# A change to a kernel

A Trainium2 kernel in raw Bass. Each change is traced through the code before it is run; then its result is given, and at the end why.

## The inputs

From the reference program:

~~~python
kernel_name = 'mk_gps_d2_gnn_r16_a80ff8'
~~~

The reference program's inputs, by name, type and shape:

~~~text
x: float32 [6250, 256]
src: int32 [100000]
dst: int32 [100000]
edge_weight: float32 [100000]
L0_gnn_w1: float32 [256, 256]
L0_gnn_gamma1: float32 [256]
L0_gnn_beta1: float32 [256]
L0_gnn_w2: float32 [256, 256]
L0_gnn_eps_weight: float32 [1]
L0_gnn_gamma_h: float32 [256]
L0_gnn_beta_h: float32 [256]
L0_mix_wq: float32 [256, 256]
L0_mix_bq: float32 [256]
L0_mix_wk: float32 [256, 256]
L0_mix_bk: float32 [256]
L0_mix_wv: float32 [256, 256]
L0_mix_bv: float32 [256]
L0_mix_wo: float32 [256, 256]
L0_mix_bo: float32 [256]
L0_ffn_router_w: float32 [32, 256]
L0_ffn_router_b: float32 [32]
L0_ffn_W1: float32 [32, 256, 64]
L0_ffn_b1: float32 [32, 64]
L0_ffn_W2: float32 [32, 64, 256]
L0_ffn_b2: float32 [32, 256]
L1_gnn_W1: float32 [256, 256]
L1_gnn_b1: float32 [256]
L1_gnn_W2: float32 [256, 256]
L1_gnn_b2: float32 [256]
L1_mix_W_qk: float32 [2, 256, 256]
L1_mix_b_qk: float32 [2, 256]
L1_mix_W_v: float32 [256, 256]
L1_mix_b_v: float32 [256]
L1_mix_gamma: float32 [256]
L1_mix_beta: float32 [256]
L1_ffn_W_fx: float32 [256, 512]
L1_ffn_b_fx: float32 [512]
L1_ffn_W_x: float32 [256, 512]
L1_ffn_b_x: float32 [512]
L1_ffn_W_slice: float32 [64, 64]
L1_ffn_b_slice: float32 [64]
L1_ffn_W_q: float32 [64, 64]
L1_ffn_W_k: float32 [64, 64]
L1_ffn_W_v: float32 [64, 64]
L1_ffn_W_out: float32 [512, 256]
L1_ffn_b_out: float32 [256]
L1_ffn_temperature: float32 [1, 8, 1, 1]
~~~

## The kernel

This version passes the check below. Parts that the changes do not touch are left out, as marked.

~~~python
from contextlib import ExitStack
import concourse.bass as bass
from concourse import mybir
F32 = mybir.dt.float32
I32 = mybir.dt.int32
BF16 = mybir.dt.bfloat16
ALU = mybir.AluOpType
ACT = mybir.ActivationFunctionType
AX = mybir.AxisListType
N, E, D = 6250, 100000, 256
P = 128
C = D // P
# ... lines 13 to 21 left out
WIN = 128
# ... lines 23 to 26 left out
HEADS, EXPERTS, HID = 8, 32, 64
# ... lines 28 to 81 left out
def pe_turn(kit, eng, bank, src, tiles, done):
    for j, w in enumerate(tiles):
        for c in range(C):
            ins = eng.transpose(bank[:, c * BODY + j * P:c * BODY + j * P + w],
                                src[0:w, j, c * P:(c + 1) * P], kit.ident[0:w, 0:w])
# ... lines 87 to 157 left out
def stage_setup(nc, kit, a, d):
    k = kit
    with Stage(nc, kit) as st:
# ... lines 161 to 175 left out
        with nc.Block() as block:
# ... lines 177 to 212 left out
            def _(pool):
# ... lines 214 to 218 left out
                pool.memset(k.ident[:], 0.0).then_inc(idn, 1)
# ... lines 220 to 226 left out
                pool.affine_select(out=k.ident[:], in_=k.ident[:], compare_op=ALU.not_equal, fill=1.0, base=0,
# ... lines 228 to 238 left out
                pool.iota(k.iota_i[:], [[1, P]], base=0, channel_multiplier=0).then_inc(idn, 1)
# ... lines 240 to 249 left out
            def _(dve):
# ... lines 251 to 256 left out
                then(dve.tensor_copy(k.iota[:], k.iota_i[:]))
# ... lines 258 to 264 left out
                then(dve.tensor_scalar(okc[0:NG, 2:3], okc[0:NG, 1:2], float(WIN - 1), None, ALU.is_le))
# ... lines 266 to 294 left out
            def _(pe):
# ... lines 296 to 304 left out
                for x in (esrc, edst, rel, eew):
                    for u in range(0, GT, 4):
                        b = go()
                        for q in range(4):
                            ins = pe.transpose(b[:, q * NG:(q + 1) * NG], x[0:NG, (u + q) * P:(u + q + 1) * P], k.ident[0:NG, 0:NG])
                        ins.then_inc(tdone, 1)
                b = go()
                pe.transpose(b[0:1, 0:NG], okc[0:NG, 0:1], k.ident[0:NG, 0:NG]).then_inc(tdone, 1)
# ... lines 313 to 315 left out
                for x in (raw["L0_gnn_w1"], raw["L0_gnn_w2"]):
                    for c in range(C):
                        b = go()
                        for o in range(C):
                            ins = pe.transpose(b[:, o * P:(o + 1) * P], x[:, o, c * P:(c + 1) * P], k.ident[:])
                        ins.then_inc(tdone, 1)
                for c in range(C):
                    b = go()
                    pe.transpose(b[:, 0:EXPERTS], rraw[:, c * P:(c + 1) * P], k.ident[0:EXPERTS, 0:EXPERTS]).then_inc(tdone, 1)
# ... lines 325 to 375 left out
class LinearAttention:
# ... lines 377 to 419 left out
    def engine(self, sp=None, act=None, dve=None, pe=None):
# ... lines 421 to 518 left out
    def turn_A(self):
# ... lines 520 to 523 left out
        for c in range(C):
            for bank, o in ((2, 0), (5, 1)):
                pe.transpose(k.bank[bank][:, c * P:(c + 1) * P], self.A[:, c, o * P:(o + 1) * P], k.ident[:])
            ins = pe.transpose(k.bank[6][0:1, c * P:(c + 1) * P], self.A[:, c, D:D + 1], k.ident[:])
# ... lines 528 to 531 left out
        for bank, o in ((2, 0), (5, 1)):
# ... lines 533 to 639 left out
    def turn_back(self, v, _):
# ... lines 641 to 645 left out
        for j, w in enumerate(self.tiles(v)):
            for c in range(C):
                ins = pe.transpose(k.bank[6][0:w, j * D + c * P:j * D + (c + 1) * P], self.s[:, c, j * P:j * P + w], k.ident[:])
# ... lines 649 to 661 left out
class Between:
# ... lines 663 to 702 left out
    def engine(self, sp=None, act=None, dve=None, pe=None):
# ... lines 704 to 710 left out
        sp, j, u, before = self.e_sp, n % self.XN, n % self.KEYS, n - self.XN
# ... lines 712 to 784 left out
    def spread(self):
        pe, k = self.e_pe, self.k
        pe.wait_ge(self.mb_done, 1)
        for c in range(C):
            ins = pe.matmul(k.bank[4][:, c * P:(c + 1) * P], self.mb[:, c, :], k.ident[:], start=True, stop=True)
# ... lines 790 to 867 left out
    def turn_t(self, i, w):
        pe, k = self.e_pe, self.k
        wait(pe, self.t_done, i + 1)
        for c in range(C):
            ins = pe.transpose(k.bank[6][:, c * P:c * P + w], self.t[i % self.T][0:w, c * P:(c + 1) * P], k.ident[0:w, 0:w])
# ... lines 873 to 888 left out
    def turn_A(self):
# ... lines 890 to 892 left out
        for c in range(C):
            for o in range(C):
                ins = pe.transpose(k.bank[2 + o][:, c * P:(c + 1) * P], self.A[:, c, o * P:(o + 1) * P], k.ident[:])
# ... lines 896 to 945 left out
class Slices:
# ... lines 947 to 972 left out
    def engine(self, sp=None, act=None, dve=None, pe=None):
# ... lines 974 to 1008 left out
    def turn2(self, i, w):
# ... lines 1010 to 1013 left out
        for c in range(C):
            ins = pe.transpose(k.bank[2][:, c * P:c * P + w], self.xn[i % self.XN][0:w, c * P:(c + 1) * P], k.ident[0:w, 0:w])
# ... lines 1016 to 1021 left out
    def mix(self, i, w):
# ... lines 1023 to 1027 left out
        for c in range(C):
            ins = pe.matmul(k.bank[2][0:w, c * P:(c + 1) * P], self.h[i % 2][:, c, 0:w], k.ident[:], start=False, stop=(c == C - 1))
# ... lines 1030 to 1040 left out
        ins.then_inc(self.stat_done, 1)
        wait(dve, self.stat_done, i + 1)
        wait(dve, self.xn3_done, i)
        dve.bn_aggr(self.mv[0:w, :], self.stat[0:w, :, :].rearrange("p c s -> p (c s)")).then_inc(self.mv_done, 1)
    def root(self, i, w):
        act, k = self.e_act, self.k
        wait(act, self.mv_done, i + 1)
        wait(act, self.rs_done, i)
        act.activation(self.sd[0:w, :], self.mv[0:w, 1:2], ACT.Sqrt, bias=k.eps[0:w, :]).then_inc(self.sd_done, 1)
    def normalise(self, i, w):
        dve, x3, xn3 = self.e_dve, self.x3(i, w), self.xn3[i % self.LG]
        wait(dve, self.sd_done, i + 1)
        wait(dve, self.xn3_done, i)
        dve.reciprocal(self.rs[0:w, :], self.sd[0:w, :]).then_inc(self.rs_done, 1)
        wait(dve, self.rs_done, i + 1)
        wait(dve, self.summed, i - self.LG + 1)
        dve.tensor_scalar(xn3[0:w, :].rearrange("p (c n) -> p c n", c=C), x3, self.mv[0:w, 0:1], self.rs[0:w, :], ALU.subtract, ALU.mult).then_inc(self.xn3_done, 1)
    def turn3(self, i, w):
        pe, k = self.e_pe, self.k
        wait(pe, self.xn3_done, i + 1)
        for c in range(C):
            ins = pe.transpose(k.bank[2][:, c * P:c * P + w], self.xn3[i % self.LG][0:w, c * P:(c + 1) * P], k.ident[0:w, 0:w])
        ins.then_inc(self.turned3, 1)
    def copy_xnT3(self, i, w):
        act = self.e_act
        wait(act, self.turned3, i + 1)
        wait(act, self.lg_psum, i - 1)
        act.activation(self.xnT3[i % 2][:, :, 0:w], chunks(self.k.bank[2])[:, :, 0:w], ACT.Copy).then_inc(self.xnT3_done, 1)
    def logits(self, i, w):
        pe, k = self.e_pe, self.k
        wait(pe, self.xnT3_done, i + 1)
        wait(pe, self.lg_done, i)
        wait(pe, self.swT_done, i - 1)
        for c in range(C):
            ins = pe.matmul(k.bank[6][0:w, :], self.xnT3[i % 2][:, c, 0:w], k.wxs[:, c, :], start=(c == 0), stop=(c == C - 1))
        ins.then_inc(self.lg_psum, 1)
    def below_max(self, i, w):
        dve, k, lg, mx = self.e_dve, self.k, self.lg[i % self.LG], self.mx[i % 2]
        wait(dve, self.lg_psum, i + 1)
        wait(dve, self.summed, i - self.LG + 1)
        wait(dve, self.sw_turned, i - self.LG + 1)
        dve.tensor_tensor(lg[0:w, :], k.bank[6][0:w, :], k.bxs[0:w, :], ALU.add).then_inc(self.lg_done, 1)
        wait(dve, self.lg_done, i + 1)
        dve.tensor_reduce(mx[0:w, :], self.heads(lg, w), AX.X, ALU.max).then_inc(self.mx_done, 1)
        wait(dve, self.mx_done, i + 1)
        dve.tensor_tensor(self.heads(lg, w), self.heads(lg, w), self.over(mx, w), ALU.subtract).then_inc(self.sub_done, 1)
    def exp(self, i, w):
        act, lg = self.e_act, self.lg[i % self.LG]
        wait(act, self.sub_done, i + 1)
        act.activation(lg[0:w, :], lg[0:w, :], ACT.Exp).then_inc(self.e_done, 1)
    def weights(self, i, w):
        dve, lg = self.e_dve, self.lg[i % self.LG]
        wait(dve, self.e_done, i + 1)
        wait(dve, self.sw_done, i)
        dve.tensor_reduce(self.tot[0:w, :], self.heads(lg, w), AX.X, ALU.add).then_inc(self.tot_done, 1)
        wait(dve, self.tot_done, 2 * i + 1)
        dve.reciprocal(self.tot[0:w, :], self.tot[0:w, :]).then_inc(self.tot_done, 1)
        wait(dve, self.tot_done, 2 * i + 2)
        dve.tensor_tensor(self.heads(lg, w), self.heads(lg, w), self.over(self.tot, w), ALU.mult).then_inc(self.sw_done, 1)
    def sums(self, i, w):
        pe, k, lg = self.e_pe, self.k, self.lg[i % self.LG]
        wait(pe, self.sw_done, i + 1)
        last = i == NTILE - 1
        for q in range(HEADS * SLICES // P):
            sw = lg[0:w, q * P:(q + 1) * P]
            ins = pe.matmul(k.bank[3 + q // 2][:, q % 2 * D:(q % 2 + 1) * D], sw, self.xn3[i % self.LG][0:w, :], start=(i == 0 and q % 2 == 0), stop=last and q % 2 == 1)
        ins.then_inc(self.summed, 1)
    def turn_sw(self, i, w):
        pe, k, lg = self.e_pe, self.k, self.lg[i % self.LG]
        wait(pe, self.sw_done, i + 1)
        wait(pe, self.lg_done, min(i + 2, NTILE))
        for q in range(HEADS * SLICES // P):
            ins = pe.transpose(k.bank[6][:, q * P:q * P + w], lg[0:w, q * P:(q + 1) * P], k.ident[0:w, 0:w])
        ins.then_inc(self.sw_turned, 1)
    def copy_swT(self, i, w):
        act = self.e_act
        wait(act, self.sw_turned, i + 1)
        wait(act, self.stored[i % 2], 16 * (i // 2))
        for q in range(HEADS * SLICES // P):
            ins = act.activation(self.swT[i % 2][:, q, 0:w], self.k.bank[6][:, q * P:q * P + w], ACT.Copy, accum_out=self.k.norms[:, q, i:i + 1])
# ... lines 1121 to 1127 stand in the diff
        side = side_of(st, a, d)
        g = [st.sb(f"g{r}", [P, GT, GW]) for r in range(RING)]
        m = [st.sb(f"m{r}", [P, GT, P]) for r in range(ONEHOTS)]
        eq = [st.sb(f"eq{r}", [P, GT, P], BF16) for r in range(ONEHOTS)] if count else []
        s = [st.sb(f"s{h}", [P, SW]) for h in range(2)]
        drow = st.sb("drow", [P, P], I32)
        ndup = st.sb("ndup", [P, 1])
        sidx = st.sb("sidx", [P, 1], I32)
        gathered = [[st.pool_dma(f"gathered{r}_{h}") for h in range(2)] for r in range(RING)]
        m_done, multiplied, copied, window_turned, acc_added, ones_set = (
            st.sem(n) for n in ("m_done", "multiplied", "copied", "window_turned", "acc_added", "ones_set"))
        blank, cleared, row_loaded, dup_done, idx_done, weighted, row_done, scattered, at_loaded, at_turned = (
            st.sem(n) for n in ("blank", "cleared", "row_loaded", "dup_done", "idx_done", "weighted", "row_done", "scattered", "at_loaded", "at_turned"))
        gsp, gact, gpool, fetched = st.sem("gsp"), st.sem("gact"), st.sem("gpool"), st.pool_dma("fetched")
        NB = NG // 2
        ROUNDS = max(NB + 1, NTILE + side.longest)
        def at_step(steps, name, i):
            for fn, lag in steps.get(name, ()):
                if 0 <= i - lag < NTILE:
                    fn(i - lag, width(i - lag))
        def main_sp(sp):
            for i in range(NTILE):
                side.move(i, width(i))
        def main_pool(pool):
            for n in range(NG):
                for u in range(GT):
                    if u % 4 == 0:
                        wait(pool, multiplied, 2 * (n - RING) + u // 4 + 1)
                    t = n * GT + u
                    pool.indirect_dma_start(g[n % RING][:, u, 0:D], None, table, bass.IndirectOffsetOnAxis(ap=k.src_i[:, t:t + 1], axis=0)).then_inc(gathered[n % RING][u // 4], 16)
        def main_act(act):
            def copy(n):
                wait(act, multiplied, 2 * (n + 1))
                wait(act, window_turned, n - 1)
                act.activation(s[n % 2][:], k.bank[n % 2][:, 0:SW], ACT.Copy).then_inc(copied, 1)
            for i in range(ROUNDS):
                for slot in range(2 * GT):
                    if slot == 1 and 0 < i <= NB:
                        copy(2 * i - 1)
                    if slot == 9 and i < NB:
                        copy(2 * i)
                    at_step(side.act, slot, i)
        def main_dve(dve):
            def prepare(n):
                if n >= NG:
                    return
                r = n % ONEHOTS
                wait(dve, multiplied, 2 * (n - ONEHOTS + 1))
                for u in range(GT):
                    t = n * GT + u
                    if count:
                        dve.tensor_scalar(eq[r][:, u, :], k.iota[:], k.rel_f[:, t:t + 1], None, ALU.is_equal)
                    ins = dve.tensor_scalar(m[r][:, u, :], k.iota[:], k.rel_f[:, t:t + 1], k.ew_f[:, t:t + 1], ALU.is_equal, ALU.mult)
                ins.then_inc(m_done, 1)
            def finish(n):
                base = dve.value_load(k.base_i[0:1, n:n + 1], min_val=0, max_val=N)
                wait(dve, window_turned, n + 1)
                wait(dve, acc_added, n)
                if count:
                    to = k.dinv[0:2, bass.ds(base, WIN)]
                    dve.tensor_tensor(to, k.bank[7][0:2, D:D + WIN], to, ALU.add)
                at = k.accT[:, :, bass.ds(base, WIN)]
                dve.tensor_tensor(at, chunks(k.bank[7]), at, ALU.add).then_inc(acc_added, 1)
            if count:
                for r in range(RING):
                    ins = dve.memset(g[r][:, :, D:D + 1], 1.0)
                ins.then_inc(ones_set, 1)
            prepare(0)
            prepare(1)
            for i in range(ROUNDS):
                for h in range(2):
                    at_step(side.dve, (h, "a"), i)
                    prepare(2 * i + h + 2)
                    if 0 < 2 * i + h <= NG:
                        finish(2 * i + h - 1)
                        if side.follows and h == 0:
                            wait(dve, acc_added, 2 * i)
                    at_step(side.dve, (h, "b"), i)
        def main_pe(pe):
            def turn_window(n):
                wait(pe, copied, n + 1)
                wait(pe, acc_added, n)
                if count:
                    pe.transpose(k.bank[7][0:2, D:D + WIN], s[n % 2][:, D:SW], k.ident[:])
                for c in range(C):
                    ins = pe.transpose(k.bank[7][:, c * P:(c + 1) * P], s[n % 2][:, c * P:(c + 1) * P], k.ident[:])
                ins.then_inc(window_turned, 1)
            def tile(n, u):
                r, o, b = n % RING, n % ONEHOTS, k.bank[n % 2]
                if u == 0:
                    wait(pe, m_done, n + 1)
                    wait(pe, copied, n - 1)
                    if count:
                        wait(pe, ones_set, 1)
                if u % 4 == 0:
                    wait(pe, gathered[r][u // 4], 64 * (n // RING + 1))
                ins = pe.matmul(b[:, 0:GW], m[o][:, u, :], g[r][:, u, :], start=(u == 0), stop=(u == GT - 1 and not count))
                if count:
# ... lines 1226 to 1231 stand in the diff
                    if n < NG:
                        tile(n, slot % GT)
                    if slot % GT == 3 and 0 < n <= NG:
                        turn_window(n - 1)
                    at_step(side.pe, slot, i)
        def tiles_of_edges(eng, body):
            body(0)
            with eng.Fori(1, NET) as t:
                body(t)
        def tiles_of_nodes(eng, body):
            body(0)
            with eng.Fori(1, NTILE - 1) as t:
                body(t)
            body(NTILE - 1)
        gx = g[0][:, 0, 0:D]
        flat = lambda t: t[:].rearrange("p u d -> p (u d)")[:, 0:AW]
        gw, r = flat(g[1]), flat(g[2])
        ma, mb = m[0][:, 0, :], m[1][:, 0, :]
        gidx = st.sb("gidx", [P, 1], I32)
        def general_sp(sp):
            sp.wait_ge(blank, 1)
            for n in range(NTILE):
                sp.dma_start(d.acc[n * P:(n + 1) * P, :], r).then_inc(cleared, 16)
            def body(t):
                wait(sp, m_done, t, gsp)
                wait(sp, dup_done, 2 * t, gsp)
                sp.dma_start(drow[:], bass.AP(tensor=d.dst.tensor, offset=t * P, ap=[[0, P], [1, P]])).then_inc(row_loaded, 16)
            tiles_of_edges(sp, body)
            sp.wait_ge(scattered, 16 * NET)
            def back(t):
                wait(sp, acc_added, t, gsp)
                sp.dma_start(gw, tile_rows(d.acc, t, P)).then_inc(at_loaded, 16)
            tiles_of_nodes(sp, back)
        def general_pool(pool):
            pool.wait_ge(cleared, 16 * NTILE)
            def body(t):
                wait(pool, idx_done, t + 1, gpool)
                wait(pool, weighted, t, gpool)
                pool.indirect_dma_start(gx, None, table, bass.IndirectOffsetOnAxis(ap=gidx[:], axis=0)).then_inc(fetched, 16)
                wait(pool, row_done, t + 1, gpool)
                wait(pool, scattered, 16 * t, gpool)
                pool.indirect_dma_start(d.acc, bass.IndirectOffsetOnAxis(ap=sidx[:], axis=0), r, None,
                                        bounds_check=N - 1, oob_is_err=False, compute_op=ALU.add).then_inc(scattered, 16)
            tiles_of_edges(pool, body)
            pool.wait_ge(scattered, 16 * NET)
        def general_act(act):
            def body(t):
                wait(act, multiplied, t, gact)
                wait(act, fetched, 16 * (t + 1), gact)
                act.activation(gw[:, 0:D], gx, ACT.Copy, scale=k.ew_f[:, bass.ds(t, 1)])
                act.activation(gw[:, D:D + 1], k.ew_f[:, bass.ds(t, 1)], ACT.Copy)
                act.activation(gw[:, D + 1:AW], k.ones[:, 0:1], ACT.Copy).then_inc(weighted, 1)
            tiles_of_edges(act, body)
        def general_dve(dve):
            dve.memset(r, 0.0).then_inc(blank, 1)
            dve.wait_ge(cleared, 16 * NTILE)
            def body(t):
                wait(dve, weighted, t)
                dve.tensor_copy(gidx[:], k.src_i[:, bass.ds(t, 1)]).then_inc(idx_done, 1)
                wait(dve, multiplied, t)
                wait(dve, row_loaded, 16 * (t + 1))
                dve.tensor_scalar(ma, drow[:], k.dst_f[:, bass.ds(t, 1)], None, ALU.is_equal).then_inc(m_done, 1)
                wait(dve, dup_done, 2 * t)
                wait(dve, m_done, t + 1)
                dve.tensor_tensor(mb, ma, k.tri[:], ALU.mult).then_inc(dup_done, 1)
                wait(dve, dup_done, 2 * t + 1)
                wait(dve, row_done, t)
                dve.tensor_reduce(ndup[:], mb, AX.X, ALU.add).then_inc(dup_done, 1)
                wait(dve, dup_done, 2 * t + 2)
                wait(dve, scattered, 16 * t)
                dve.scalar_tensor_tensor(out=sidx[:], in0=ndup[:], scalar=FAR, in1=k.dst_f[:, bass.ds(t, 1)], op0=ALU.mult, op1=ALU.add)
                wait(dve, multiplied, t + 1)
                dve.tensor_copy(r, k.bank[0][:, 0:AW]).then_inc(row_done, 1)
            tiles_of_edges(dve, body)
            def back(t):
                w = width(t)
                wait(dve, at_turned, t + 1)
                wait(dve, acc_added, t)
                if count:
                    dve.tensor_copy(k.dinv[0:2, bass.ds(t * P, w)], k.bank[1][0:2, D:D + w])
# ... lines 1312 to 1318 left out
        def general_pe(pe):
# ... lines 1320 to 1325 left out
            def back(t):
                wait(pe, at_loaded, 16 * (t + 1))
                wait(pe, acc_added, t)
                if count:
                    pe.transpose(k.bank[1][0:2, D:D + P], gw[:, D:AW], k.ident[:])
                for c in range(C):
                    ins = pe.transpose(k.bank[1][:, c * P:(c + 1) * P], gw[:, c * P:(c + 1) * P], k.ident[:])
# ... lines 1333 to 1397 left out
def stage_gnn_first(nc, kit, a, d):
    k = kit
    with Stage(nc, kit) as st:
# ... lines 1401 to 1415 left out
        with nc.Block() as block:
# ... lines 1417 to 1454 left out
            def _(pe):
                for i in range(NBLK):
# ... lines 1457 to 1463 left out
                    if 0 <= h < HEADS:
                        wait(pe, wfirst, 16 * 6)
                        wait(pe, wxT_done, h)
                        for c in range(C):
                            ins = pe.transpose(k.bank[4][0:SDIM, c * P:(c + 1) * P], wx[:, c, h * SDIM:(h + 1) * SDIM], k.ident[:])
# ... lines 1469 to 1477 left out
                for c in range(C):
                    for o in range(C):
                        ins = pe.transpose(k.bank[7][:, c * D + o * P:c * D + (o + 1) * P], raw_q[:, o, c * P:(c + 1) * P], k.ident[:])
                ins.then_inc(q_turned, 1)
                wait(pe, raised, 6)
                pe.transpose(k.bank[6][:, 0:NTILE], degt[:, 0, :], k.ident[0:NTILE, 0:NTILE]).then_inc(wd_psum, 1)
# ... lines 1484 to 1622 left out
def stage_route(nc, kit, a, d):
    k = kit
    LASTT = NTILE - 1
    with Stage(nc, kit) as st:
# ... lines 1627 to 1633 left out
        with Stage(nc, kit) as sr:
# ... lines 1635 to 1644 left out
            count = sr.sb("count", [P, EXPERTS])
# ... lines 1646 to 1667 left out
            with nc.Block() as block:
# ... lines 1669 to 1709 left out
                def _(dve):
# ... lines 1711 to 1723 left out
                    then(dve.memset(count[:], 0.0))
# ... lines 1725 to 1736 left out
                    def choose(u):
# ... lines 1738 to 1745 left out
                        then(dve.scalar_tensor_tensor(out=eq[0:w, at, :], in0=eq[0:w, at, :], scalar=-64.0, in1=over_tiles(k.iota[0:w, 0:EXPERTS], w, m), op0=ALU.mult, op1=ALU.add))
                        then(dve.tensor_reduce(first[0:w, at], eq[0:w, at, :], AX.X, ALU.min))
                        dve.tensor_tensor(one[0:w, at, :], eq[0:w, at, :], over_experts(first[0:w, at], w, m), ALU.is_equal).then_inc(one_done, 1)
                    def place(u):
# ... lines 1750 to 1756 left out
                        then(dve.tensor_tensor(eq[0:w, at, :], bank[0:w, 0:m * EXPERTS].rearrange("p (t e) -> p t e", e=EXPERTS), over_tiles(count[0:w, :], w, m), ALU.add))
                        then(dve.tensor_tensor(eq[0:w, at, :], eq[0:w, at, :], one[0:w, at, :], ALU.mult))
                        dve.tensor_tensor(count[:], count[:], bank[:, 4 * EXPERTS:5 * EXPERTS], ALU.add).then_inc(counted, 1)
# ... lines 1760 to 1764 left out
                    dve.scalar_tensor_tensor(out=k.tail_row[:], in0=k.iota[0:1, 0:EXPERTS], scalar=float(REGION * P), in1=count[0:1, :], op0=ALU.mult, op1=ALU.add).then_inc(tails_known, 1)
                    then(dve.tensor_scalar(pages_i[:], count[:], float(P - 1), None, ALU.add))
# ... lines 1767 to 1785 left out
                def _(pe):
                    def turn_back(u):
                        wait(pe, r_done, u.n + 1)
                        wait(pe, x1_done, u.n - 1)
                        for j, w in enumerate(u.tiles):
                            for c in range(C):
                                ins = pe.transpose(k.bank[6 + u.n % 2][0:w, j * D + c * P:j * D + (c + 1) * P], rT[u][:, c, j * P:j * P + w], k.ident[:])
# ... lines 1793 to 1824 left out
                    pe.transpose(k.bank[0][0:1, P:P + SORTED], tab[0:SORTED, 0:1], k.ident[0:SORTED, 0:SORTED])
                    pe.transpose(k.bank[0][0:1, 2 * P:2 * P + SORTED], tab[0:SORTED, 1:2], k.ident[0:SORTED, 0:SORTED]).then_inc(tab_turned, 1)
        stage_experts(nc, kit, a, d, one, rank, tstart, tails)
def stage_experts(nc, kit, a, d, one, rank, tstart, tails):
# ... lines 1829 to 1831 left out
    with Stage(nc, kit) as st:
# ... lines 1833 to 1852 left out
        with nc.Block() as block:
# ... lines 1854 to 1875 left out
            def _(pe):
                pe.wait_ge(padded, 2 * DEEP + 2)
                def turn(t):
# ... lines 1879 to 1881 left out
                    for c in range(C):
                        ins = pe.transpose(k.bank[j][:, c * P:(c + 1) * P], xt[r][:, c::C], k.ident[:])
# ... lines 1884 to 2029 left out
def stage_heads(nc, kit, a, d):
# ... lines 2031 to 2033 left out
    with Stage(nc, kit) as st:
# ... lines 2035 to 2041 left out
        with nc.Block() as block:
# ... lines 2043 to 2060 left out
            def _(pe):
                pe.wait_ge(t_read, 1)
                for c in range(NC4):
                    for o in range(C):
                        pe.transpose(k.bank[o][:, c * P:(c + 1) * P], Tt[:, c, o * P:(o + 1) * P], k.ident[:])
                    ins = pe.transpose(k.bank[2][0:1, c * P:(c + 1) * P], Tt[:, c, D:D + 1], k.ident[:])
# ... lines 2067 to 2081 left out
        with nc.Block() as block:
            @block.tensor
            def _(pe):
# ... lines 2085 to 2100 left out
                for h in range(HEADS):
                    ins = pe.transpose(b[6][0:SLICES, hs(h)], at[:, h, :], k.ident[0:SLICES, 0:SLICES])
# ... lines 2103 to 2203 left out
def build(nc, a, out):
    HS = HEADS * SLICES
    with ExitStack() as ctx:
# ... lines 2207 to 2212 left out
        k.bank = [ctx.enter_context(nc.psum_tensor(f"bank{b}", [P, 512], F32)) for b in range(8)]
# ... lines 2214 to 2224 left out
        k.ident = sb("ident", [P, P])
# ... lines 2226 to 2229 left out
        k.iota = sb("iota", [P, P])
# ... lines 2231 to 2267 left out
        with ExitStack() as early:
# ... lines 2269 to 2273 left out
            stage_aggregate(nc, k, a, d, d.xn, LinearAttention, count=True)
# ... lines 2275 to 2332 left out
~~~

## The check

Each version is built for the chip and then run in the instruction-level simulator with its race detector on. The run must end, and the outputs must be finite and agree with the reference within bounds. A version can fail by a data race, a semaphore race, a deadlock, NaN or inf, wrong values, a read of memory that it has not written, or a refusal by the build. The simulator fills memory that was never written with NaN and refuses most reads of bytes that still belong to an earlier tile. The race detector takes semaphore waits and drains, with what follows from them, as order. Queue order serves between TensorE's matmuls and transposes, except in the row-tile case below; on another engine it does not order a compute instruction's write after an earlier compute instruction's read, whatever the distance. It also counts as data races, when nothing orders them, two engines on one PSUM bank and 32-partition quadrant, reads included; two matmuls from different row tiles of one tiling mode into one bank and quadrant; and two Pool instructions in which different Q7 cores both read or both write the same 16 partitions, the cores being counted from each operand's start partition. A wait on an engine's compute instruction covers its earlier compute instructions. Most reads of SBUF or PSUM bytes last written under another tensor's name are refused, padding included.

## Change 1, to the kernel above

~~~diff
--- before.py
+++ after.py
@@ -1121,7 +1121,7 @@
         ins.then_inc(self.swT_done, 1)
 def stage_aggregate(nc, kit, a, d, table, side_of, count=False):
     k = kit
-    RING, ONEHOTS = 4 if count else 5, 3
+    RING, ONEHOTS, FILL = 4 if count else 5, 3, 4
     GW = D + 1 if count else D
     SW = GW + 1 if count else D
     with Stage(nc, kit) as st:
@@ -1226,6 +1226,8 @@
                     ins = pe.matmul(b[:, GW:SW], eq[o][:, u, :], k.ones_b[:, 0:1], start=False, stop=(u == GT - 1))
                 if u % 4 == 3:
                     ins.then_inc(multiplied, 1)
+                    for _ in range(FILL):
+                        pe.matmul(k.bank[7][:, D + WIN:D + WIN + P], k.ident[:], k.iota[:], start=True, stop=True)
             for i in range(ROUNDS):
                 for slot in range(2 * GT):
                     n = 2 * i + slot // GT
~~~

### Trace

1. Hunk 1 adds a constant `FILL = 4` beside `RING` and `ONEHOTS`; no buffer changes. Hunk 2 adds, in `main_pe`'s `tile`, after `ins.then_inc(multiplied, 1)`, four matmuls into `k.bank[7][:, D + WIN:D + WIN + P]`, with operands `k.ident` and `k.iota`, `start=True, stop=True`. No semaphore is waited on or incremented.

2. Shapes. D + WIN = 256 + 128 = 384 and the end is 512, so the output is columns 384 to 511 of bank 7, all 128 partitions. The bank tensor is [P, 512] F32, so the access is in bounds and within one 2 KiB bank. `k.ident` and `k.iota` are both `sb(..., [P, P])`, with 128 stationary columns and 128 moving columns. The output goes to PSUM and the operands are in SBUF, which suits TensorE.

3. Who writes the operands? Setup writes `k.ident` by `pool.memset` and `affine_select`, and `k.iota` by `tensor_copy(k.iota[:], k.iota_i[:])`. Both are used by name in earlier stages and by `prepare` here. No unwritten read shows, and neither tensor is written in the printed lines of this stage.

4. Do the fillers damage data? The columns 384 to 511 are not read by `finish`: it reads `chunks(k.bank[7])`, columns 0 to 255, and with `count` it reads `k.bank[7][0:2, D:D + WIN]`, columns 256 to 383. `start=True` clears the has_written bits of the whole bank but leaves the data. The other PE writers of bank 7 in `turn_window` are fp32 transposes, each complete in one instruction, so there is no open sum there to lose. The running sums in `tile` are in banks 0 and 1. Values survive on this ground.

5. Does the moved tail disturb `multiplied`? The increment is attached to the real matmul before the fillers, so its count stays 2 per group, and the fillers are not covered by it. Anything waiting on `multiplied` does not wait for the fillers of that same half. Nothing is added to any count, so no new deadlock or semaphore ambiguity appears.

6. Who else touches bank 7? DVE does, in `finish(n)`: after `wait(dve, window_turned, n + 1)` it reads bank 7 over partitions 0 to 127, then increments `acc_added`. The original PE writes there are guarded by `wait(pe, acc_added, n)` in `turn_window`. The question is whether the fillers have a similar guard.

7. First trip, i = 0. Two increments of `multiplied` per group at `u % 4 == 3` fit GT = 8. Slots 0 to 7 run group 0, with fillers at slots 3 and 7; no window is turned yet. Slots 8 to 11 run tile(1, 0..3), with fillers at slot 11, then `turn_window(0)`: it waits copied 1 and acc_added 0, transposes, and raises window_turned to 1. DVE `finish(0)` is now free to read bank 7. PE goes on with tile(1, 4), waiting only for `gathered[1][1]` at 64, then 5, 6, 7, and issues four fillers into bank 7 at slot 15. The first PE wait that covers `finish(0)` is acc_added 1 in `turn_window(1)`, at slot 3 of i = 1.

8. Does another wait close it? `gathered` follows Pool, whose gathers wait on `multiplied` of group n - RING, not on `acc_added`. `m_done` for group 2 is reached by `prepare(2)`, before `finish(0)` in DVE order. `copied` comes from ACT, which waits `window_turned`, not `acc_added`. So slot 15 is unordered with `finish(0)`.

9. Middle trip, n = 50 (i = 25): `turn_window(49)` at slot 3 raises window_turned to 50; `finish(49)` reads while the slot 7 fillers of group 50 write. The slot 3 fillers of group 51 precede `turn_window(50)`'s wait for acc_added 50, so they too can meet that read. For the final group the same holds at its u = 7.

10. Do different columns help? The Trainium skill's PSUM page states that a TensorE write and a VectorE access in one bank and 32-partition quadrant collide even at disjoint columns, and that the bank must be guarded by semaphores. The fillers cover all four quadrants. The side's PE steps are left out; a printed guard does not exist, and an incidental one would have to sit between the turn and slot 7 or 15 of every round.

11. Weighing: values, bounds, operands and counts hold. The fault met first is the unguarded PE write to bank 7 against DVE's read in `finish`, from group 1 onward. The forecast is a data race, of the PSUM bank kind.

Verdict before the run: it fails with a data race (chance of passing: 4 in 100).

### Result

The version failed with a data race.

~~~text
PsumBankConflict: PSUM bank conflict (core 0): PE WRITE(bank7) and the earlier DVE READ(bank7) both use PSUM bank 7, partitions 0-31, and nothing orders them: the earlier instruction is DVE instruction #275 and engine PE is only synchronized with DVE instructions through #257.
Prior Instruction I-5556 : DVE TensorTensor out=[dt.float32@accT_set:R[DVE_tmp_5557][[12800, 128], [6400, 2], [1, 128]]] in=[dt.float32@bank7_set:[[512, 128], [1, 256]], dt.float32@accT_set:R[DVE_tmp_5557][[12800, 128], [6400, 2], [1, 128]]] op=AluOpType.add  update:S[acc_added_3]++1
Current Instruction I-10189 :  PE Matmult out=[dt.float32@bank7_set+384:[[512, 128], [1, 128]]] in=[dt.float32@iota_set:[[128, 128], [1, 128]], dt.float32@ident_set:[[128, 128], [1, 128]]] start_tensor_calc=True stop_tensor_calc=True tile_size=(128, 128) tile_position=(0, 0) 
~~~

## Trying a fix

Step 7 found it: the message's PE Matmult at `bank7_set+384` is a filler, and DVE #275 is the `finish` read, past #257. The fillers need a bank that `tile` owns: `b`, under `copied`, without clearing its open sum, ahead of the matmul carrying `multiplied`. Both half-group places stay.

~~~diff
--- before.py
+++ after.py
@@ -1222,4 +1222,7 @@
                 if u % 4 == 0:
                     wait(pe, gathered[r][u // 4], 64 * (n // RING + 1))
+                if u % 4 == 3:
+                    for _ in range(FILL):
+                        pe.matmul(b[:, D + WIN:D + WIN + P], k.ident[:], k.iota[:], start=False, stop=False)
                 ins = pe.matmul(b[:, 0:GW], m[o][:, u, :], g[r][:, u, :], start=(u == 0), stop=(u == GT - 1 and not count))
                 if count:
@@ -1227,6 +1230,4 @@
                 if u % 4 == 3:
                     ins.then_inc(multiplied, 1)
-                    for _ in range(FILL):
-                        pe.matmul(k.bank[7][:, D + WIN:D + WIN + P], k.ident[:], k.iota[:], start=True, stop=True)
             for i in range(ROUNDS):
                 for slot in range(2 * GT):
~~~

ACT reads bank `n % 2` only after `multiplied` reaches 2(n + 1), which now covers the fillers, and `copied` guards reuse. Columns 384 to 511 lie beyond `SW`, at most 258. `start=False` keeps the partial sums' bits; the bank-wide clear at `u == 0` lets the first filler overwrite. The new risk is a check on a filler group that never stops, but the count column already shares the bank's start in this way. No count changes, so passing is likely. Chance of passing: 93 in 100.

The patched version passed the check.

The run confirms that the `finish` conflict is gone and that `start=False` in `b` harms no sum; the patched version was not run on a chip. The patch cures the fault: the fillers use the bank that `tile` already holds under `copied`, and bank 7 takes no filler. It gives up an overlap: the fillers now precede each `multiplied` increment, so its waiters on Pool, DVE and ACT also wait for them.

## Why change 1 failed

The rule in the check, and on the Trainium skill's PSUM page, goes by bank and 32-partition quadrant, not by columns. Before the change `turn_window`'s writes to bank 7 were protected by `wait(pe, acc_added, n)`; the fillers had no such wait. On a chip overlapping accesses would do harm: the page gives `PSUM_COLLISION`, status 1004, and wrong data for colliding readers. This was not run on a chip.

The trace in hindsight. The forecast was right. Steps 6 to 8 decided it: the printed waits on `m_done`, `copied` and `gathered` give PE no order behind `finish(n)` before the wait on `acc_added` in `turn_window(n + 1)`. One label in step 9 is false: the fillers of group 51 that precede `turn_window(50)` stand at `u` = 3, which is slot 11 of round 25, not slot 3. The order it argues from is right. Step 3 is false in part: `prepare` uses `k.iota` but not `k.ident`, which `turn_window` reads in this stage. Its conclusion on unwritten reads does not change.

Steps 7 and 10 rested on left-out lines: the places of the side's PE steps in the rounds, and some of their waits, are not printed. Step 10 goes too far in calling the side's PE steps left out: `turn3`, `logits`, `sums` and `turn_sw` of `Slices`, a class of the same form as `LinearAttention`, are printed with waits on semaphores that DVE raises, and such a wait can put PE behind a `finish` that DVE issued earlier. The result settles that doubt for the reported pair: nothing in them gave order. That pair was met in the first round, with the read of `finish(0)`.

To carry over. When matmuls are added that write unused columns of a PSUM bank, find each other engine's access to that bank and quadrant, and what orders it before or after the new write; disjoint columns give no protection within a quadrant.
